# A change to a kernel

A Trainium2 kernel in Tile. Each change is traced through the code before it is run; then its result is given, and at the end why.

## The reference

~~~python
import numpy as np
import jax
import jax.numpy as jnp
def _softmax(x, axis=-1):
    return jax.nn.softmax(x, axis=axis)
def _gelu(x):
    return jax.nn.gelu(x, approximate=True)
def _silu(x):
    return jax.nn.silu(x)
def _sigmoid(x):
    return jax.nn.sigmoid(x)
def _layernorm(x, axis=-1, eps=1e-05):
    m = jnp.mean(x, axis=axis, keepdims=True)
    v = jnp.var(x, axis=axis, keepdims=True)
    return (x - m) / jnp.sqrt(v + eps)
def _scatter_add(tgt, idx, src, axis=0):
    return tgt.at[idx].add(src)
def _segment_sum(src, seg, n):
    return jax.ops.segment_sum(src, seg, n)
kernel_name = 'mk_sandwich_d1_jaxref_r4_050e3d'
def setup_inputs(seed: int=0):
    np.random.seed(seed)
    _w = jnp.asarray
    def _L0_attn_setup():
        import jax, jax.numpy as jnp
        import numpy as np
        H = 1024
        D = H // 4
        key = jax.random.key(seed)
        k1, k2, k3, k4, k5 = jax.random.split(key, 5)
        x = jax.random.normal(k1, (4, 1024, H), dtype=jnp.float32)
        s_in = 1.0 / np.sqrt(H)
        Wqkv = jax.random.normal(k2, (H, 3 * D), dtype=jnp.float32) * s_in
        bqkv = jax.random.normal(k3, (3 * D,), dtype=jnp.float32) * 0.01
        Wo = jax.random.normal(k4, (D, H), dtype=jnp.float32) * (1.0 / np.sqrt(D))
        bo = jax.random.normal(k5, (H,), dtype=jnp.float32) * 0.01
        return {'x': x, 'Wqkv': Wqkv, 'bqkv': bqkv, 'Wo': Wo, 'bo': bo}
    _L0_attn_in = _L0_attn_setup()
    def _L0_ffn_setup():
        import jax, jax.numpy as jnp
        import numpy as np
        D = 1024
        F = 2752
        B, S = (4, 512)
        key = jax.random.key(seed)
        k_x, k_g, k_u, k_d = jax.random.split(key, 4)
        scale = 0.02
        return {'x': jax.random.normal(k_x, (B, S, D), dtype=jnp.float32), 'W_gate': jax.random.normal(k_g, (F, D), dtype=jnp.float32) * scale, 'W_up': jax.random.normal(k_u, (F, D), dtype=jnp.float32) * scale, 'W_down': jax.random.normal(k_d, (D, F), dtype=jnp.float32) * scale}
    _L0_ffn_in = _L0_ffn_setup()
    _d = {'L0_attn_x': _L0_attn_in['x'], 'L0_attn_Wqkv': _L0_attn_in['Wqkv'], 'L0_attn_bqkv': _L0_attn_in['bqkv'], 'L0_attn_Wo': _L0_attn_in['Wo'], 'L0_attn_bo': _L0_attn_in['bo'], 'L0_ffn_W_gate': _L0_ffn_in['W_gate'], 'L0_ffn_W_up': _L0_ffn_in['W_up'], 'L0_ffn_W_down': _L0_ffn_in['W_down']}
    _x0 = _d['L0_attn_x']
    _d['L0_attn_x'] = jax.random.normal(jax.random.fold_in(jax.random.key(seed), 1), (1, 2048, 1024), dtype=_x0.dtype)
    del _x0
    return _d
def reference(L0_attn_x, L0_attn_Wqkv, L0_attn_bqkv, L0_attn_Wo, L0_attn_bo, L0_ffn_W_gate, L0_ffn_W_up, L0_ffn_W_down):
    def _L0_attn_ref(x, Wqkv, bqkv, Wo, bo):
        import jax, jax.numpy as jnp
        import numpy as np
        H = 1024
        D = H // 4
        B, S, C = x.shape
        d = C // 4
        qkv = jnp.einsum('bsc,cf->bsf', x, Wqkv) + bqkv
        qkv = qkv.reshape(B, S, 3, d)
        q, k, v = (qkv[:, :, 0], qkv[:, :, 1], qkv[:, :, 2])
        scale = 1.0 / jnp.sqrt(jnp.float32(d)).astype(x.dtype)
        attn = jnp.einsum('bqd,bkd->bqk', q, k) * scale
        attn = jax.nn.softmax(attn, axis=-1)
        out = jnp.einsum('bqk,bkd->bqd', attn, v)
        return jnp.einsum('bqd,dc->bqc', out, Wo) + bo
    def _L0_ffn_ref(x, W_gate, W_up, W_down):
        import jax, jax.numpy as jnp
        import numpy as np
        D = 1024
        F = 2752
        B, S = (4, 512)
        out_shape = x.shape[:-1] + (W_down.shape[0],)
        xt = x.reshape(-1, x.shape[-1])
        up = xt @ W_up.T
        gate = jax.nn.silu(xt @ W_gate.T)
        y = gate * up @ W_down.T
        return y.reshape(out_shape)
    x = L0_attn_x
    x = x + _layernorm(_L0_attn_ref(_layernorm(x, axis=-1), L0_attn_Wqkv, L0_attn_bqkv, L0_attn_Wo, L0_attn_bo), axis=-1)
    x = x + _layernorm(_L0_ffn_ref(_layernorm(x, axis=-1), L0_ffn_W_gate, L0_ffn_W_up, L0_ffn_W_down), axis=-1)
    return x
_drawn_inputs = setup_inputs
def setup_inputs(seed=0):
    import zlib
    import numpy as np
    out = dict(_drawn_inputs(seed))
    spreads = {}
    factors = {}
    for name, (base, spread) in spreads.items():
        noise = np.random.default_rng([zlib.crc32(name.encode()), seed]).standard_normal(out[name].shape)
        drawn = base * np.exp(spread * noise) if base else spread * noise
        out[name] = jnp.asarray(drawn.astype(out[name].dtype))
    for name, factor in factors.items():
        out[name] = (out[name] * factor).astype(out[name].dtype)
    return out
~~~

## The kernel

This version passes the check below.

~~~python
from contextlib import ExitStack
import concourse.bass as bass
import concourse.tile as tile
from concourse import mybir
from concourse.masks import make_identity
from concourse._compat import with_exitstack
F32 = mybir.dt.float32
F32R = mybir.dt.float32r
AF = mybir.ActivationFunctionType
ALU = mybir.AluOpType
AX = mybir.AxisListType
PSUM = bass.MemoryType.PSUM
P = 128
T = 2048
C = 1024
D = 256
F = 2752
NT = T // P
NC_ = C // P
G = 512
NG = T // G
TB = G // P
FB = F // P
FR = F - FB * P
NKB = T // P
EPS = 1e-5
@with_exitstack
def block_kernel(ctx, tc, x, wqk, wv, bqk, bv, wo, bo, wgu, wlast, wd, out):
    nc = tc.nc
    def pool(name, side=None, **kw):
        return tc.alloc_tile_pool(name=name, bufs=1, side=side, reuse_waits="tile", **kw)
    def tl(p, shape, dt, name):
        return p.tile(shape, dt, tag=name, name=name, bufs=1)
    cpool = pool("const")
    ident = tl(cpool, [P, P], F32, "ident")
    make_identity(nc, ident)
    bqk_s = tl(cpool, [P, 4], F32, "bqk_s")
    bv_s = tl(cpool, [P, D], F32, "bv_s")
    bo_s = tl(cpool, [P, C], F32, "bo_s")
    mhalf = tl(cpool, [P, 1], F32, "mhalf")
    nc.vector.memset(mhalf, -0.5)
    ones = tl(cpool, [P, 2], F32, "ones")
    nc.vector.memset(ones, 1.0)
    NSM = 10
    small = [tl(cpool, [P, 32], F32, f"small{i}") for i in range(NSM)]
    small_n = [0]
    def small_tile():
        small_n[0] += 1
        return small[small_n[0] % NSM]
    bank_pool = pool("banks", space=PSUM)
    bank = [tl(bank_pool, [P, 512], F32, f"bank{i}") for i in range(8)]
    dram = ctx.enter_context(tc.tile_pool(name="dram", bufs=1, space=bass.MemoryType.DRAM))
    q_d = [tl(dram, [P, 2, G], F32, f"q_d{g}") for g in range(NG)]
    xn_d = [tl(dram, [P, C], F32, f"xn_d{t}") for t in range(TB)]
    at_d = [tl(dram, [P, C], F32, f"at_d{t}") for t in range(NT)]
    x1_d = [tl(dram, [P, C], F32, f"x1_d{t}") for t in range(NT)]
    a1 = tl(cpool, [P, 8, 2, 512], F32R, "a1")
    a2 = tl(cpool, [P, 8, 2, 512], F32R, "a2")
    f4 = [tl(cpool, [P, C], F32, f"f4_{i}") for i in range(5)]
    f2 = [tl(cpool, [P, 512], F32, f"f2_{i}") for i in range(5)]
    rpool = pool("right", side="right")
    kx = tl(rpool, [P, 8, 2, 512], F32R, "kx")
    wvo = tl(rpool, [P, 4, 2, 512], F32R, "wvo")
    qa = tl(rpool, [P, 2, 2, 512], F32R, "qa")
    def slot(t, i):
        return t[:, i, :, :]
    def f32(ap):
        return ap.bitcast(F32)
    def split(hi, lo, src, lo_engine=None):
        nc.scalar.copy(hi, src)
        (lo_engine or nc.vector).tensor_tensor(lo, src, f32(hi), ALU.subtract)
    def norm_stats(halves):
        s = small_tile()
        for i, h in enumerate(halves):
            nc.vector.bn_stats(s[:, 6 * i : 6 * i + 6], h)
        return norm_finish(s)
    def norm_finish(s):
        nc.vector.bn_aggr(s[:, 12:14], s[:, 0:12])
        nc.gpsimd.tensor_scalar(s[:, 14:15], s[:, 13:14], EPS, None, ALU.add)
        nc.gpsimd.tensor_tensor(s[:, 15:16], s[:, 14:15], mhalf, ALU.pow)
        return s[:, 12:13], s[:, 15:16], s
    def norm_rows(t):
        m, r, _ = norm_stats([t[:, 0:512], t[:, 512:1024]])
        nc.vector.tensor_scalar(t, t, m, r, ALU.subtract, ALU.mult)
    def transpose_rows(t, dst, tb, banks):
        for hf in range(2):
            b = banks[hf]
            for j in range(4):
                cb = 4 * hf + j
                nc.tensor.transpose(b[:, j * P : (j + 1) * P], t[:, cb * P : (cb + 1) * P], ident)
            src = b.rearrange("p (j t) -> p j t", j=4)
            cols = slice(tb * P, (tb + 1) * P)
            split(dst[:, 4 * hf : 4 * hf + 4, 0, cols], dst[:, 4 * hf : 4 * hf + 4, 1, cols], src)
    def mm3(o, w, m, first, last):
        nc.tensor.matmul(o, w[0], m[0], start=first, stop=False)
        nc.tensor.matmul(o, w[0], m[1], start=False, stop=False)
        nc.tensor.matmul(o, w[1], m[0], start=False, stop=last)
    def kT(d, g):
        return slot(kx, 4 * d + g)
    vt = a1.rearrange("p a b c -> p (a b c)").rearrange("p (k h d) -> p k h d", h=2, d=D)
    xin, wraw, qst = f4[0:3], f4[3:5], f2[0:2]
    vst = [f2[4][:, 0:D], f2[4][:, D:]]
    wv_s = wvo.rearrange("p a b c -> p (a b c)").rearrange("p (k h d) -> p k h d", h=2, d=D)
    wqk_pool = pool("wqk", side="right")
    wqk_s = [tl(wqk_pool, [P, 8, 2, P], F32R, f"wqk{i}") for i in range(4)]
    x0_pool = pool("x0")
    xT = [tl(x0_pool, [P, 8, 2, G], F32R, "xT0"), a2]
    def load_x(t):
        nc.sync.dma_start(xin[t % 3], x[t * P : (t + 1) * P, :])
    raw_n = [0]
    def load_wqk(i):
        r = wraw[raw_n[0] % 2].rearrange("p (c f) -> p c f", f=P)
        raw_n[0] += 1
        nc.scalar.dma_start(r, wqk[i])
        split(wqk_s[i][:, :, 0, :], wqk_s[i][:, :, 1, :], r)
    def load_wv(i):
        r = wraw[raw_n[0] % 2].rearrange("p (c f) -> p c f", f=D)
        raw_n[0] += 1
        nc.scalar.dma_start(r, wv[:, 4 * i : 4 * i + 4, :])
        split(wv_s[:, 4 * i : 4 * i + 4, 0, :], wv_s[:, 4 * i : 4 * i + 4, 1, :], r)
    def prep1(t, banks):
        norm_rows(xin[t % 3])
        transpose_rows(xin[t % 3], xT[(t // TB) % 2], t % TB, banks)
        if t + 3 < NT:
            load_x(t + 3)
    def qk(g, i, b):
        xg = xT[g % 2]
        for c in range(8):
            mm3(b, (wqk_s[i][:, c, 0, :], wqk_s[i][:, c, 1, :]), (xg[:, c, 0, :], xg[:, c, 1, :]), c == 0, c == 7)
        if i < 2 or g == 0:
            dst = kT(i, g) if i < 2 else qa[:, i - 2, :, :]
            nc.scalar.activation(dst[:, 0, :], b, AF.Identity, bias=bqk_s[:, i : i + 1])
            nc.vector.scalar_tensor_tensor(dst[:, 1, :], b, bqk_s[:, i : i + 1], f32(dst[:, 0, :]), ALU.add, ALU.subtract)
        else:
            s = qst[i % 2]
            nc.scalar.activation(s, b, AF.Identity, bias=bqk_s[:, i : i + 1])
            nc.sync.dma_start(q_d[g][:, i - 2, :], s)
    def v_block(g, tb, b):
        xg = xT[g % 2]
        cols = slice(tb * P, (tb + 1) * P)
        for c in range(8):
            nc.tensor.matmul(b, xg[:, c, 0, cols], wv_s[:, c, :, :].rearrange("p a f -> p (a f)"), start=(c == 0), stop=False)
            nc.tensor.matmul(b[:, D:], xg[:, c, 1, cols], wv_s[:, c, 0, :], start=False, stop=(c == 7))
        k = g * TB + tb
        s = vst[tb % 2]
        nc.vector.tensor_tensor(s, b[:, :D], bv_s, ALU.add)
        nc.vector.tensor_tensor(s, b[:, D:], s, ALU.add)
        split(vt[:, k, 0, :], vt[:, k, 1, :], s)
    load_x(0)
    load_wv(0)
    load_x(1)
    load_wv(1)
    load_x(2)
    nc.scalar.dma_start(bv_s, bv.partition_broadcast(P))
    nc.scalar.dma_start(bqk_s, bqk)
    for tb in range(TB):
        prep1(tb, (bank[2 * (tb % 2)], bank[2 * (tb % 2) + 1]))
        load_wqk(tb)
        v_block(0, tb, bank[6 + tb % 2])
    nc.scalar.dma_start(bo_s, bo.partition_broadcast(P))
    NS = 24
    NPS = 8
    LAG = 2
    qraw = f4[4].rearrange("p (d q) -> p d q", d=2)
    qs, st, ps = [qa, None], [None] * NS, [None] * NPS
    mx, acc = f2[0:2], f2[3:5]
    oT = a2[:, 0:2, :, :]
    xr, at = f4[0:2], f4[2:4]
    wo_s = wvo.rearrange("p a b c -> p (a b c)").rearrange("p (d h c) -> p d h c", d=2, h=2)
    def stile(g, kb):
        return st[(16 * g + kb + 8) % NS]
    def pslot(g, kb):
        return ps[(16 * g + kb) % NPS]
    def q_load(g):
        nc.sync.dma_start(qraw, q_d[g])
        q = qs[g % 2]
        nc.gpsimd.tensor_copy(q[:, :, 0, :], qraw)
        nc.gpsimd.tensor_tensor(q[:, :, 1, :], qraw, f32(q[:, :, 0, :]), ALU.subtract)
    def scores(g, kb):
        b = bank[kb % 4]
        q = qs[g % 2]
        cols = slice((kb % 4) * P, (kb % 4 + 1) * P)
        for d in range(2):
            k = kT(d, kb // 4)
            mm3(b, (k[:, 0, cols], k[:, 1, cols]), (q[:, d, 0, :], q[:, d, 1, :]), d == 0, d == 1)
        nc.scalar.copy(stile(g, kb), b)
        if kb == 1:
            nc.vector.tensor_tensor(mx[g % 2], b, stile(g, 0), ALU.max)
        elif kb > 1:
            nc.vector.tensor_tensor(mx[g % 2], b, mx[g % 2], ALU.max)
    def max_rows(g, b):
        for j in range(4):
            nc.tensor.transpose(b[:, j * P : (j + 1) * P], mx[g % 2][:, j * P : (j + 1) * P], ident)
        s = small_tile()
        nc.vector.tensor_reduce(s[:, 0:4], b.rearrange("p (j k) -> p j k", j=4), AX.X, ALU.max)
        nc.vector.tensor_copy(mx[g % 2].rearrange("p (j k) -> p j k", j=4), s[:, 0:4].unsqueeze(2).to_broadcast([P, 4, P]))
    def max_cols(g, b):
        for j in range(4):
            nc.tensor.transpose(b[:, j * P : (j + 1) * P], mx[g % 2][:, j * P : (j + 1) * P], ident)
        nc.scalar.copy(mx[g % 2], b)
    def shift_exp(n):
        g, kb = divmod(n, NKB)
        s = stile(g, kb)
        tc.keep_in_program_order(nc.vector.tensor_tensor(s, s, mx[g % 2], ALU.subtract))
        nc.scalar.activation(s, s, AF.Exp, scale=1.0 / 16.0)
    def split_p(n):
        g, kb = divmod(n, NKB)
        s, p = stile(g, kb), pslot(g, kb)
        split(p[:, 0, :], p[:, 1, :], s)
        if kb == 1:
            nc.gpsimd.tensor_tensor(acc[g % 2], s, stile(g, 0), ALU.add)
        elif kb > 1:
            nc.gpsimd.tensor_tensor(acc[g % 2], s, acc[g % 2], ALU.add)
    soft_n = [0, 0]
    def soft_step(limit):
        if soft_n[0] < min(limit + LAG, NG * NKB):
            shift_exp(soft_n[0])
            soft_n[0] += 1
        if soft_n[1] < limit and soft_n[1] <= soft_n[0] - LAG or soft_n[0] == NG * NKB and soft_n[1] < limit:
            split_p(soft_n[1])
            soft_n[1] += 1
    def attend(g, kb):
        p = pslot(g, kb)
        for d in range(2):
            cols = slice(d * P, (d + 1) * P)
            mm3(bank[4 + d], (vt[:, kb, 0, cols], vt[:, kb, 1, cols]), (p[:, 0, :], p[:, 1, :]), kb == 0, kb == NKB - 1)
    def attend_out():
        for d in range(2):
            split(oT[:, d, 0, :], oT[:, d, 1, :], bank[4 + d])
    def proj(g):
        b = bank[4]
        for tb in range(TB):
            nc.tensor.matmul(b[:, 2 * tb : 2 * tb + 2], acc[g % 2][:, tb * P : (tb + 1) * P], ones, start=True, stop=True)
        rs = small_tile()
        nc.vector.reciprocal(rs[:, 0:8], b[:, 0:8])
        for tb in range(TB):
            i = g * TB + tb
            a = at[tb % 2]
            for h in range(2):
                b = bank[((6, 0, 2, 6) if g < 2 else (6, 2, 6, 2))[tb] + h]
                cols = slice(h * 512, h * 512 + 512)
                tok = slice(tb * P, (tb + 1) * P)
                for d in range(2):
                    mm3(b, (oT[:, d, 0, tok], oT[:, d, 1, tok]), (wo_s[:, d, 0, cols], wo_s[:, d, 1, cols]), d == 0, d == 1)
                nc.vector.scalar_tensor_tensor(a[:, cols], b, rs[:, 2 * tb : 2 * tb + 1], bo_s[:, cols], ALU.mult, ALU.add)
            nc.sync.dma_start(at_d[i], a)
    def residual(t, a, xt):
        nc.sync.dma_start(a, at_d[t])
        nc.sync.dma_start(xt, x[t * P : (t + 1) * P, :])
        m, r, s = norm_stats([a[:, 0:512], a[:, 512:1024]])
        nc.gpsimd.tensor_scalar(s[:, 16:17], m, r, -1.0, ALU.mult, ALU.mult)
        nc.scalar.activation(a, a, AF.Identity, bias=s[:, 16:17], scale=r)
        nc.gpsimd.tensor_tensor(xt, xt, a, ALU.add)
        nc.sync.dma_start(x1_d[t], xt)
        m, r, s = norm_stats([xt[:, 0:512], xt[:, 512:1024]])
        nc.gpsimd.tensor_scalar(s[:, 16:17], m, r, -1.0, ALU.mult, ALU.mult)
        nc.scalar.activation(a, xt, AF.Identity, bias=s[:, 16:17], scale=r)
    for g in range(NG):
        for i in range(4):
            qk(g, i, bank[4 + i % 2])
            if g + 1 < NG:
                prep1((g + 1) * TB + i, (bank[2 * (i % 2)], bank[2 * (i % 2) + 1]))
        if 0 < g < NG - 1:
            for tb in range(TB):
                v_block(g, tb, bank[6 + tb % 2])
    x0_pool.release()
    wqk_pool.release()
    spool = pool("s")
    qp_pool = pool("qp", side="right")
    qb = tl(qp_pool, [P, 2, 2, 512], F32R, "qb")
    p01 = tl(qp_pool, [P, 2, 2, 512], F32R, "p01")
    xi = [tl(qp_pool, [P, C], F32, f"xi{i}") for i in range(4)]
    for i in range(NS):
        st[i] = xi[i // 2][:, (i % 2) * 512 : (i % 2) * 512 + 512] if i < 8 else tl(spool, [P, 512], F32, f"st{i}")
    qs[1] = qb
    for i in range(NPS):
        ps[i] = slot(p01, i) if i < 2 else slot(a2, i)
    for kb in range(NKB):
        scores(0, kb)
    q_load(1)
    for tb in range(TB):
        v_block(NG - 1, tb, bank[6 + tb % 2])
        if tb == 1:
            max_rows(0, bank[4])
        if tb == 3:
            max_cols(0, bank[5])
    for d in range(2):
        nc.scalar.dma_start(xr[d], wo[d * P : (d + 1) * P, :])
        split(wo_s[:, d, 0, :], wo_s[:, d, 1, :], xr[d])
    def as_wt(t):
        return t.rearrange("p a b c -> p (a b c)").rearrange("p (c h f) -> p c h f", h=2, f=P)
    wt = [as_wt(qb), as_wt(qa)]
    wr = [f4[4]]
    xT3 = kx
    gu = {}
    w_n, wd_n = [0], [0]
    def load_w(src):
        i = w_n[0]
        w_n[0] += 1
        r, w = wr[i % len(wr)].rearrange("p (c f) -> p c f", f=P), wt[i % len(wt)]
        nc.sync.dma_start(r, src)
        split(w[:, :, 0, :], w[:, :, 1, :], r)
        return w
    def gemm_gu(w, b):
        for c in range(8):
            mm3(b, (w[:, c, 0, :], w[:, c, 1, :]), (xT3[:, c, 0, :], xT3[:, c, 1, :]), c == 0, c == 7)
    for g in range(NG):
        if g + 1 < NG:
            for kb in range(NKB):
                scores(g + 1, kb)
                if kb >= 4:
                    soft_step(g * NKB + NPS)
            if g + 2 < NG:
                q_load(g + 2)
        if g > 0:
            proj(g - 1)
        for kb in range(NKB):
            attend(g, kb)
            if g + 1 < NG and kb == 3:
                max_rows(g + 1, bank[6])
            if g + 1 < NG and kb == 5:
                max_cols(g + 1, bank[7])
            soft_step(g * NKB + kb + 1 + NPS)
            if g == 1 and kb % 5 == 0:
                residual(kb // 5, xr[0], xr[1])
                nc.sync.dma_start(xn_d[kb // 5], xr[0])
            if g == NG - 2 and kb == 8:
                for tb in range(TB):
                    nc.sync.dma_start(xi[tb], xn_d[tb])
                gu[0] = (load_w(wgu[0, 0]), load_w(wgu[0, 1]))
            if g == NG - 2 and kb > 11:
                tb = kb - 12
                transpose_rows(xi[tb], kx, tb, (bank[2 * (tb % 2)], bank[2 * (tb % 2) + 1]))
        attend_out()
        if g == NG - 2:
            gemm_gu(gu[0][0], bank[0])
            gemm_gu(gu[0][1], bank[1])
    spool.release()
    spool = pool("p3")
    wt += [tl(spool, [P, 8, 2, P], F32R, f"wt{i}") for i in range(2)]
    wr += [tl(spool, [P, C], F32, "wr1")]
    ht20 = tl(spool, [P, 2, 512], F32R, "ht20")
    ht21 = tl(spool, [P, 2, 512], F32R, "ht21")
    wdt = [tl(spool, [P, 2, 512], F32R, "wdt0"), slot(p01, 0), slot(p01, 1)]
    wdr = f2[3:5]
    hs = f2[0:3]
    xo = xr
    y0 = [at[i // 2][:, (i % 2) * 512 : (i % 2) * 512 + 512] for i in range(4)]
    ht = [slot(a1, i) for i in range(8)] + [slot(a2, i) for i in range(8)] + [slot(wvo, i) for i in range(4)] + [ht20, ht21]
    def load_wd(fb, half, w=None):
        i = wd_n[0]
        wd_n[0] += 1
        r = wdr[i % 2]
        if w is None:
            w = wdt[i % 3]
        n = P if fb < FB else FR
        nc.sync.dma_start(r[:n, :], wd[fb * P : fb * P + n, half * 512 : half * 512 + 512])
        if fb < FB:
            split(w[:, 0, :], w[:, 1, :], r)
        else:
            split(w[0:FR, 0, :], w[FR : 2 * FR, 0, :], r[:FR, :])
        return w
    proj(NG - 1)
    nc.vector.memset(f32(ht[FB]), 0.0)
    h_n = [0]
    def gate_up(fb, mm, step, done=False):
        s = hs[h_n[0] % 3]
        h_n[0] += 1
        h = ht[fb]
        if fb < FB:
            bg, bu = mm[(2 * step) % 4], mm[(2 * step + 1) % 4]
            if not done:
                gemm_gu(gu[fb][0], bg)
                gemm_gu(gu[fb][1], bu)
            nc.scalar.activation(s, bg, AF.Silu)
            nc.vector.tensor_tensor(s, bu, s, ALU.mult)
            split(h[:, 0, :], h[:, 1, :], s)
        else:
            b = mm[(2 * step) % 4]
            gemm_gu(gu[fb][0], b)
            nc.scalar.activation(s[:FR, :], b[:FR, :], AF.Silu)
            nc.vector.tensor_tensor(s[:FR, :], b[FR : 2 * FR, :], s[:FR, :], ALU.mult)
            nc.scalar.copy(h[:FR, 0, :], s[:FR, :])
            nc.vector.tensor_copy(h[FR : 2 * FR, 0, :], s[:FR, :])
            nc.vector.tensor_tensor(h[:FR, 1, :], s[:FR, :], f32(h[:FR, 0, :]), ALU.subtract)
    def down(fb, w, acc):
        h = ht[fb]
        for tb in range(TB):
            cols = slice(tb * P, (tb + 1) * P)
            if fb < FB:
                mm3(acc[tb], (h[:, 0, cols], h[:, 1, cols]), (w[:, 0, :], w[:, 1, :]), fb == 0, False)
            else:
                nc.tensor.matmul(acc[tb], h[:, 0, cols], w[:, 0, :], start=False, stop=False)
                nc.tensor.matmul(acc[tb], h[:, 1, cols], w[:, 0, :], start=False, stop=True)
    for g in range(NG):
        mm = bank[0:4] if g % 2 == 0 else bank[4:8]
        acc = bank[4:8] if g % 2 == 0 else bank[0:4]
        for fb in range(FB + 1):
            if fb not in gu:
                gu[fb] = (load_w(wgu[fb, 0]), load_w(wgu[fb, 1])) if fb < FB else (load_w(wlast),)
            gate_up(fb, mm, fb, done=(g == 0 and fb == 0))
            if fb > 0:
                down(fb - 1, load_wd(fb - 1, 0), acc)
        gu = {}
        down(FB, load_wd(FB, 0), acc)
        for tb in range(TB):
            nc.vector.tensor_copy(y0[tb], acc[tb])
        for fb in range(FB + 1):
            down(fb, load_wd(fb, 1), mm)
            if g + 1 < NG and fb >= 4 and fb % 4 == 0 and fb // 4 <= TB:
                tb = fb // 4 - 1
                a = xi[2 * (tb % 2)]
                residual((g + 1) * TB + tb, a, xi[2 * (tb % 2) + 1])
                transpose_rows(a, xT3, tb, (acc[2 * (tb % 2)], acc[2 * (tb % 2) + 1]))
        if g + 1 < NG:
            gu[0] = (load_w(wgu[0, 0]), load_w(wgu[0, 1]))
        for tb in range(TB):
            t = g * TB + tb
            xt = xo[t % 2]
            nc.sync.dma_start(xt, x1_d[t])
            m, r, s = norm_stats([y0[tb], mm[tb]])
            nc.gpsimd.tensor_scalar(s[:, 16:17], m, r, -1.0, ALU.mult, ALU.mult)
            z = hs[h_n[0] % 3]
            h_n[0] += 1
            nc.scalar.activation(z, mm[tb], AF.Identity, bias=s[:, 16:17], scale=r)
            nc.vector.tensor_scalar(y0[tb], y0[tb], m, r, ALU.subtract, ALU.mult)
            nc.vector.tensor_tensor(xt[:, 512:], xt[:, 512:], z, ALU.add)
            nc.gpsimd.tensor_tensor(xt[:, :512], xt[:, :512], y0[tb], ALU.add)
            nc.sync.dma_start(out[t * P : (t + 1) * P, :], xt)
    spool.release()
    qp_pool.release()
    rpool.release()
    bank_pool.release()
    cpool.release()
def kernel(L0_attn_x, L0_attn_Wqkv, L0_attn_bqkv, L0_attn_Wo, L0_attn_bo, L0_ffn_W_gate, L0_ffn_W_up, L0_ffn_W_down):
    import numpy as np
    import concourse.bacc as bacc
    from concourse.bass_utils import run_bass_kernel_spmd
    def blocks(w):
        return w.reshape(NC_, P, -1, P).transpose(2, 1, 0, 3)
    x, w, b = np.asarray(L0_attn_x), np.asarray(L0_attn_Wqkv), np.asarray(L0_attn_bqkv)
    wgt, wut = np.asarray(L0_ffn_W_gate).T, np.asarray(L0_ffn_W_up).T
    arrays = {
        "x": x.reshape(T, C),
        "wqk": blocks(np.concatenate([w[:, D : 2 * D], w[:, :D]], axis=1)),
        "wv": w[:, 2 * D :].reshape(NC_, P, D).transpose(1, 0, 2),
        "bqk": np.concatenate([b[D : 2 * D], b[:D]]).reshape(4, P).T,
        "bv": b[2 * D :],
        "wo": np.asarray(L0_attn_Wo),
        "bo": np.asarray(L0_attn_bo),
        "wgu": np.stack([blocks(wgt[:, : FB * P]), blocks(wut[:, : FB * P])], axis=1),
        "wlast": blocks(np.concatenate([wgt[:, FB * P :], wut[:, FB * P :]], axis=1))[0],
        "wd": np.asarray(L0_ffn_W_down).T,
    }
    arrays = {n: np.ascontiguousarray(a) for n, a in arrays.items()}
    nc = bacc.Bacc("TRN2", target_bir_lowering=False, num_devices=1, dynamic_dma_scratch_size=2048)
    args = [nc.dram_tensor(n, a.shape, mybir.dt.from_np(a.dtype), kind="ExternalInput").ap() for n, a in arrays.items()]
    out = nc.dram_tensor("out", (T, C), F32, kind="ExternalOutput").ap()
    with tile.TileContext(nc) as tc:
        block_kernel(tc, *args, out)
    r = run_bass_kernel_spmd(nc, [arrays], core_ids=[0])
    return r.results[0]["out"].reshape(x.shape)
~~~

## The check

Each version is built for the chip and then run in the instruction-level simulator with its race detector on. The run must end, and the outputs must be finite and agree with the reference within bounds. A version can fail by a data race, a semaphore race, a deadlock, NaN or inf, wrong values, a read of memory that it has not written, or a refusal by the build. The simulator fills memory that was never written with NaN and refuses most reads of bytes that still belong to an earlier tile. Tile gives a tile its slot at its first write; tiles of one tag take their slots in the order in which the code first writes them, while other ready work may be reordered; a deadlock over slots is found when the kernel is built.

## Change 1, to the kernel above

~~~diff
--- before.py
+++ after.py
@@ -383,15 +383,28 @@
             nc.scalar.copy(h[:FR, 0, :], s[:FR, :])
             nc.vector.tensor_copy(h[FR : 2 * FR, 0, :], s[:FR, :])
             nc.vector.tensor_tensor(h[:FR, 1, :], s[:FR, :], f32(h[:FR, 0, :]), ALU.subtract)
-    def down(fb, w, acc):
+    LATE = 8
+    def down(fb, w, acc, tbs=range(TB)):
         h = ht[fb]
-        for tb in range(TB):
+        for tb in tbs:
             cols = slice(tb * P, (tb + 1) * P)
             if fb < FB:
                 mm3(acc[tb], (h[:, 0, cols], h[:, 1, cols]), (w[:, 0, :], w[:, 1, :]), fb == 0, False)
             else:
                 nc.tensor.matmul(acc[tb], h[:, 0, cols], w[:, 0, :], start=False, stop=False)
                 nc.tensor.matmul(acc[tb], h[:, 1, cols], w[:, 0, :], start=False, stop=True)
+    def finish(t, s, y0, y1, xt):
+        nc.vector.bn_stats(s[:, 6:12], y1)
+        m, r, _ = norm_finish(s)
+        nc.vector.tensor_scalar(y0, y0, m, r, ALU.subtract, ALU.mult)
+        nc.vector.tensor_scalar(s[:, 16:17], m, r, -1.0, ALU.mult, ALU.mult)
+        z = hs[h_n[0] % 3]
+        h_n[0] += 1
+        nc.scalar.activation(z, y1, AF.Identity, bias=s[:, 16:17], scale=r)
+        nc.vector.tensor_tensor(xt[:, :512], xt[:, :512], y0, ALU.add)
+        nc.sync.dma_start(out[t * P : (t + 1) * P, :512], xt[:, :512])
+        nc.vector.tensor_tensor(xt[:, 512:], xt[:, 512:], z, ALU.add)
+        nc.scalar.dma_start(out[t * P : (t + 1) * P, 512:], xt[:, 512:])
     for g in range(NG):
         mm = bank[0:4] if g % 2 == 0 else bank[4:8]
         acc = bank[4:8] if g % 2 == 0 else bank[0:4]
@@ -403,30 +416,37 @@
                 down(fb - 1, load_wd(fb - 1, 0), acc)
         gu = {}
         down(FB, load_wd(FB, 0), acc)
+        ys = [small_tile() for tb in range(TB)]
         for tb in range(TB):
             nc.vector.tensor_copy(y0[tb], acc[tb])
-        for fb in range(FB + 1):
+            nc.vector.bn_stats(ys[tb][:, 0:6], y0[tb])
+        last = g == NG - 1
+        if last:
+            for tb in range(TB):
+                nc.sync.dma_start(xi[tb], x1_d[g * TB + tb])
+        late = {}
+        for fb in range(FB + 1 - LATE if last else FB + 1):
             down(fb, load_wd(fb, 1), mm)
-            if g + 1 < NG and fb >= 4 and fb % 4 == 0 and fb // 4 <= TB:
+            if last and len(late) < LATE:
+                late[FB + 1 - LATE + len(late)] = load_wd(FB + 1 - LATE + len(late), 1, slot(kx, len(late)))
+            if g + 1 < NG and fb % 4 == 1 and fb // 4 < TB:
+                tb = fb // 4
+                residual((g + 1) * TB + tb, xi[2 * (tb % 2)], xi[2 * (tb % 2) + 1])
+            if g + 1 < NG and fb % 4 == 0 and 0 < fb // 4 <= TB:
                 tb = fb // 4 - 1
-                a = xi[2 * (tb % 2)]
-                residual((g + 1) * TB + tb, a, xi[2 * (tb % 2) + 1])
-                transpose_rows(a, xT3, tb, (acc[2 * (tb % 2)], acc[2 * (tb % 2) + 1]))
+                transpose_rows(xi[2 * (tb % 2)], xT3, tb, (acc[2 * (tb % 2)], acc[2 * (tb % 2) + 1]))
         if g + 1 < NG:
             gu[0] = (load_w(wgu[0, 0]), load_w(wgu[0, 1]))
         for tb in range(TB):
             t = g * TB + tb
-            xt = xo[t % 2]
-            nc.sync.dma_start(xt, x1_d[t])
-            m, r, s = norm_stats([y0[tb], mm[tb]])
-            nc.gpsimd.tensor_scalar(s[:, 16:17], m, r, -1.0, ALU.mult, ALU.mult)
-            z = hs[h_n[0] % 3]
-            h_n[0] += 1
-            nc.scalar.activation(z, mm[tb], AF.Identity, bias=s[:, 16:17], scale=r)
-            nc.vector.tensor_scalar(y0[tb], y0[tb], m, r, ALU.subtract, ALU.mult)
-            nc.vector.tensor_tensor(xt[:, 512:], xt[:, 512:], z, ALU.add)
-            nc.gpsimd.tensor_tensor(xt[:, :512], xt[:, :512], y0[tb], ALU.add)
-            nc.sync.dma_start(out[t * P : (t + 1) * P, :], xt)
+            if last:
+                for fb in range(FB + 1 - LATE, FB + 1):
+                    down(fb, late[fb], mm, [tb])
+                xt = xi[tb]
+            else:
+                xt = xo[tb % 2]
+                nc.sync.dma_start(xt, x1_d[t])
+            finish(t, ys[tb], y0[tb], mm[tb], xt)
     spool.release()
     qp_pool.release()
     rpool.release()
@@ -456,7 +476,7 @@
     nc = bacc.Bacc("TRN2", target_bir_lowering=False, num_devices=1, dynamic_dma_scratch_size=2048)
     args = [nc.dram_tensor(n, a.shape, mybir.dt.from_np(a.dtype), kind="ExternalInput").ap() for n, a in arrays.items()]
     out = nc.dram_tensor("out", (T, C), F32, kind="ExternalOutput").ap()
-    with tile.TileContext(nc) as tc:
+    with tile.TileContext(nc, schedule_with_timeline_sim=True) as tc:
         block_kernel(tc, *args, out)
     r = run_bass_kernel_spmd(nc, [arrays], core_ids=[0])
     return r.results[0]["out"].reshape(x.shape)
~~~

### Trace

1. The diff, hunk by hunk.
 - `LATE = 8`; `down` gains `tbs`, so it can write a subset of the accumulator banks.
 - New `finish(t, s, y0, y1, xt)` takes a prefilled small tile `s`. It writes columns 6:12, 12:16 and 16:17 of it, a slot of `hs`, `y0` and `xt`, and issues two half-width output DMAs on sync and scalar.
 - In the group loop, `ys` takes four small tiles and `bn_stats` fills their columns 0:6 early.
 - For the last group, `xi[tb]` is loaded from `x1_d`, and eight `wd` blocks go into `slot(kx, 0..7)`.
 - `residual` moves to `fb % 4 == 1`, while the transposes stay at fb = 4, 8, 12, 16.
 - The tail calls `finish`, and in the last group it first runs the eight late `down` steps per `tb`.
 - `TileContext` gains `schedule_with_timeline_sim=True`.

2. Loop bounds of the late weights. FB = 2752 // 128 = 21 and FR = 64, so FB + 1 = 22. In the last group the main loop is `range(14)`, fb = 0..13. Late keys are `14 + len(late)`: trip 0 loads 14, trip 7 loads 21, and trip 8 sees `len(late) == 8` and stops. The tail reads late[14..21], so all exist. Every fb from 0 to 21 is applied once to each `tb`.

3. Shape and contents of the late slots. `slot(kx, i)` is [P, 2, 512] F32R, the same shape as `wdt0`. For fb = 21, `load_wd` writes `w[0:FR, 0, :]` and `w[FR : 2 * FR, 0, :]`, i.e. partitions 0..127 of plane 0. `down` at fb = FB reads only `w[:, 0, :]`. No unwritten byte is read there.

4. Is `kx` still needed in the last group? It is `xT3`, read by `gemm_gu` inside `gate_up`. All 22 `gate_up` calls of g = 3 stand before the first late load, and no transposes into `xT3` follow because `g + 1 < NG` is false. The overwrite is a tracked WAR on the same tile, closed by program order of the `gate_up` calls and Tile's dependency.

5. PSUM accumulation in the last group. mm = bank[4:8], one bank per `tb`. fb = 0 carries `start=True`, later ones `start=False`, and `stop=True` is on fb = 21. Bank 4 gets 14..21, then bank 5, and so on; no other group opens in those banks. The Trainium skill's PSUM page makes `first_mm` clear the bits of its own bank only, so interleaving across banks does not disturb sums. `finish(t, ...)` reads mm[tb] after its own stop.

6. `xi` in the last group. Four tiles receive `x1_d[12..15]`, which were written by `residual(12..15)` during g = 2. The latest earlier readers of `xi[0]` and `xi[2]` are the g = 2 transposes, and all are earlier in the program. `xi` belongs to `qp_pool`, released only after the loop.

7. The moved residuals. Trips fb = 1, 5, 9, 13 give tb = 0..3 with pairs (xi0, xi1), (xi2, xi3), (xi0, xi1), (xi2, xi3). Transposes at fb = 4, 8, 12, 16 read xi0, xi2, xi0, xi2. tb = 2 rewrites xi0 at fb = 9, after the transpose of tb = 0 at fb = 4; tb = 3 rewrites xi2 at 13, after 8. No row block is overwritten early.

8. Does a small tile held in `ys` survive until `finish`? `small_tile` returns `small[small_n[0] % NSM]` with NSM = 10. Let the counter be k before `ys`. For g = 0, 1, 2 the `ys` tiles are k+1, k+2, k+3, k+4. Each `residual` calls `norm_stats` twice, and each call takes one small tile:
 - fb = 1: k+5, k+6.
 - fb = 5: k+7, k+8.
 - fb = 9: k+9, k+10.
 - fb = 13: k+11, k+12.
 Modulo 10, k+11 equals k+1, which is `ys[0]`, and k+12 equals k+2, which is `ys[1]`. Four held plus eight taken is twelve, two more than the ring holds.

9. What is overwritten? `norm_stats` writes `s[:, 6 * i : 6 * i + 6]` for i = 0, 1, then `bn_aggr` writes 12:14. So columns 0:6 of `ys[0]` become the statistics of `a[:, 0:512]`, the attention output of row tile (g+1)*4+3. Columns 0:6 of `ys[1]` become those of `xt[:, 0:512]`, the residual stream of the same rows.
 `finish` then rewrites only `bn_stats(s[:, 6:12], y1)` before `norm_finish(s)`. Nothing restores 0:6, since the only write of y0's statistics is `nc.vector.bn_stats(ys[tb][:, 0:6], y0[tb])`, ahead of the fb loop.
 The tiles are persistent and tracked, so the accesses are ordered: first the y0 stats, then the residual stats, then the read. That is neither a race nor stale-tile access; it is a clean overwrite with finite numbers.

10. Size of the error. The FFN output has a standard deviation near 0.2: up about 0.64, times silu of a gate about 0.64, times 0.02·√2752. Variance is about 0.04. The `xt` rows are x plus a unit layernorm, with variance about 2. For `ys[1]` the aggregated variance is then about 1 instead of 0.04, so `r` is roughly five times too small for that whole row tile. For `ys[0]` the attention output before its norm is small, a standard deviation of a few hundredths, so the variance is roughly halved and `r` is about 1.4 times too large. The layernorm term has unit size, so row tiles 0, 1, 4, 5, 8, 9 are off by amounts of order one tenth to one. Six of sixteen row tiles are affected.

11. Is the last group affected? At g = 3 no residual runs, so the four `ys` tiles stay intact. For g = 0..2, `ys[2]` and `ys[3]` also survive.

12. Legality of the rest. `bn_stats` of `y0[tb]` reads 512 fp32 in SBUF, and of `y1` one bank in PSUM, on VectorE, which may read it. The vector `tensor_scalar` on [P,1] operands is all SBUF. `tensor_tensor` on `xt` and `z` is SBUF. The halves of `out` are disjoint across the two DMA queues, so their lack of mutual order does no harm. The `hs` ring of three is tracked. No new SBUF or PSUM tile is allocated, so no space sum changes. The effect of `schedule_with_timeline_sim` on order lies outside the printed lines; tracked dependencies still bind, and no cyclic wait appears in them.

13. Weighing. No build refusal, race or unwritten read came out of the steps. The ring overrun of step 8 depends on call counts alone, so it holds on every schedule. The run should end with finite outputs in which six row tiles carry a wrong normalization.

Verdict before the run: it gives wrong values (chance of passing: 3 in 100).

### Result

The version gave wrong values.

~~~text
output 0 (1, 2048, 1024): relative error 2.047e-01 (under 2e-2 is asked for); farthest at (0, 678, 358): -0.24297654628753662 for 3.28843092918396
~~~

## Trying a fix

Steps 8 to 10 found it: row 678 of the message lies in row tile 5, the `ys[1]` of g = 1, and 2.047e-01 suits six misnormalized tiles. The held statistics need storage outside the ring; `bv_s`, unread after the last `v_block`, supplies it without allocation.

~~~diff
--- before.py
+++ after.py
@@ -417,5 +417,5 @@
         gu = {}
         down(FB, load_wd(FB, 0), acc)
-        ys = [small_tile() for tb in range(TB)]
+        ys = [bv_s[:, 32 * tb : 32 * tb + 32] for tb in range(TB)]
         for tb in range(TB):
             nc.vector.tensor_copy(y0[tb], acc[tb])
~~~

The four views take columns 0 to 127 of the 256 in `bv_s`, and `small_tile` never returns them, so the eight calls from `residual` cannot reach held statistics. No space total changes. The next group's writes follow this group's `finish` as tracked dependencies, and the bias is read only in earlier `v_block` calls. The remaining risk is a smaller numeric fault hidden behind the first, or a different schedule; both seem unlikely. Chance of passing: 93 in 100.

The patched version passed the check.

The run confirms that storage outside the ring removes the wrong values; the patched version was not run on a chip. It cures the fault and keeps every part of the change. It gives up `bv_s` as a lasting bias: after the first `ys` write, columns 0:128 hold statistics, so a later `v_block` would need the bias loaded again. The printed code shows no second place to mend.

## Why change 1 failed

The rule comes from the code: `return small[small_n[0] % NSM]` with `NSM = 10` gives the same tile again after ten calls, so a held value lasts only while fewer than ten calls follow its own.

Before the change, every small tile had its last use before the next call of `small_tile`, and the statistics of `y0[tb]` and `mm[tb]` were computed together. The overwrite is properly ordered dataflow, so a chip would compute the same wrong normalization.

The trace in hindsight. Steps 8 and 9 decided it: they counted the calls inside `residual` and looked for a line that restores columns 0:6.

Step 10 puts the variance of the FFN output at about 0.04, which is low, and so gets "roughly five times too small". Silu of a gate with deviation 0.64 has rms about 0.36, so the product with up is about 0.23, the FFN output about 0.24 and its variance about 0.06. The mixed variance is about 1.03, which makes `r` about four times too small. The 1.4 for `ys[0]` recounts correctly.

Step 12 left the effect of `schedule_with_timeline_sim` open. The patched version keeps that argument and passed, so it caused no failure there in the simulator.

To carry over. When a value is newly kept in a tile from a rotating helper, count every call to that helper after the one that returned the tile and up to the value's last read, those inside called functions included. The value is safe while that count is below the ring size. Counting from the first write would miss the fault here: `ys[0]` is written only after all four tiles are taken, and eight calls follow that write, but eleven follow the call that returned it.
